# A change to a kernel

A Trainium2 kernel in Tile for eight cores. Each change is traced through the code before it is run; then its result is given, and at the end why.

## The inputs

From the reference program:

~~~python
kernel_name = 'mk_metaformer_d1_conv_nchw256_r4_f57372'
_drawn_inputs = setup_float32
def setup_float32(seed: int=0):
    np.random.seed(seed)
    _w = jnp.asarray
    def _rec_inputs():
        import jax
        import jax.numpy as jnp
        _gk = jax.random.key(0)
        x = -7.109e-05 + 0.9999 * jax.random.normal(jax.random.fold_in(_gk, 1), (16, 64, 32, 32), jnp.float32)
        return x
    x = _rec_inputs()
    def _L0_conv_setup():
        import jax, jax.numpy as jnp
        import numpy as np
        B, C, H, W_ = (16, 64, 32, 32)
        key = jax.random.key(0)
        k1, k2 = jax.random.split(key)
        x = jax.random.normal(k1, (B, C, H, W_), dtype=jnp.float32)
        Wm = jax.random.normal(k2, (C, C), dtype=jnp.float32) * (1.0 / np.sqrt(C))
        b = jnp.zeros((C,), dtype=jnp.float32)
        return {'x': x, 'W': Wm, 'b': b}
    _L0_conv_all = _L0_conv_setup()
    _L0_conv_in = {k: v for k, v in _L0_conv_all.items() if k in ('W', 'b')}
    del _L0_conv_all
    def _L0_ffn_setup():
        import math
        import jax, jax.numpy as jnp
        import numpy as np
        CAPACITY_FACTOR = 1.25
        key = jax.random.key(0)
        ks = jax.random.split(key, 5)
        B, L, D, F, E = (8, 2048, 64, 256, 8)
        h = jax.random.normal(ks[0], (B, L, D), dtype=jnp.float32)
        gate_w = jax.random.normal(ks[1], (D, E), dtype=jnp.float32) * 0.02
        gate_b = jnp.zeros((E,), dtype=jnp.float32)
        w1 = jax.random.normal(ks[2], (E, D, F), dtype=jnp.float32) * (1.0 / math.sqrt(D))
        b1 = jnp.zeros((E, F), dtype=jnp.float32)
        w2 = jax.random.normal(ks[3], (E, F, D), dtype=jnp.float32) * (1.0 / math.sqrt(F))
        b2 = jnp.zeros((E, D), dtype=jnp.float32)
        return {'h': h, 'gate_w': gate_w, 'gate_b': gate_b, 'w1': w1, 'b1': b1, 'w2': w2, 'b2': b2}
    _L0_ffn_all = _L0_ffn_setup()
    _L0_ffn_in = {k: v for k, v in _L0_ffn_all.items() if k in ('gate_w', 'gate_b', 'w1', 'b1', 'w2', 'b2')}
    del _L0_ffn_all
    return {'x': x, 'L0_conv_W': _L0_conv_in['W'], 'L0_conv_b': _L0_conv_in['b'], 'L0_ffn_gate_w': _L0_ffn_in['gate_w'], 'L0_ffn_gate_b': _L0_ffn_in['gate_b'], 'L0_ffn_w1': _L0_ffn_in['w1'], 'L0_ffn_b1': _L0_ffn_in['b1'], 'L0_ffn_w2': _L0_ffn_in['w2'], 'L0_ffn_b2': _L0_ffn_in['b2']}
def setup_float32(seed=0):
    import zlib
    import numpy as np
    out = dict(_drawn_inputs(seed))
    spreads = {'L0_conv_b': (0.0, 0.529),
     'L0_ffn_gate_b': (0.0, 0.1),
     'L0_ffn_b1': (0.0, 0.8),
     'L0_ffn_b2': (0.0, 0.8)}
    factors = {}
    for name, (base, spread) in spreads.items():
        noise = np.random.default_rng([zlib.crc32(name.encode()), seed]).standard_normal(out[name].shape)
        drawn = base * np.exp(spread * noise) if base else spread * noise
        out[name] = jnp.asarray(drawn.astype(out[name].dtype))
    for name, factor in factors.items():
        out[name] = (out[name] * factor).astype(out[name].dtype)
    return out
def setup_inputs():
    return {k: jnp.asarray(v).astype(jnp.bfloat16) for k, v in setup_float32(0).items()}
~~~

## The kernel

This version passes the check below.

~~~python
import numpy as np
import ml_dtypes
from concourse import mybir, bass
from concourse.libnrt import (
    PhysicalAddress,
    get_dma_mask_from_physical,
    logical_to_physical_core_id,
)
CAP = 2560.0
def input_shard_spec():
    return {"x": (("core_a", "core_b", "hbm"), None, None, None)}
def _consts():
    I64 = np.eye(64)
    J64 = np.ones((64, 64))
    C = I64 - J64 / 64.0
    Z = np.zeros((64, 64))
    cm = np.block([[C, Z], [Z, C]])
    dup0 = np.block([[C, C], [Z, Z]])
    dup1 = np.block([[Z, Z], [C, C]])
    blk = np.block([[J64, Z], [Z, J64]]) / 64.0
    ident = np.eye(128)
    p = np.arange(128)
    tri = (p[:, None] < p[None, :]).astype(np.float64)
    e = p % 8
    s = (p // 8 % 2) * 8 + p // 16
    trs = ((s[:, None] < s[None, :]) & (e[:, None] == e[None, :])).astype(np.float64)
    etot = (e[:, None] == np.arange(8)[None, :]).astype(np.float64)
    blk2 = np.zeros((128, 2))
    blk2[:64, 0] = 1 / 64.0
    blk2[64:, 1] = 1 / 64.0
    bm16 = np.zeros((128, 16))
    bm16[:64, :8] = 1
    bm16[64:, 8:] = 1
    sums = np.block([[Z, I64, Z], [Z, I64, Z]])
    sel = np.zeros((16, 2, 4, 128))
    for b in range(2):
        for j in range(4):
            for l in range(2):
                sel[b * 8 + 2 * j + l, b, j, l * 64:(l + 1) * 64] = 1.0
    sel = sel.reshape(16, 1024)
    ramp = np.tile(np.arange(8, 0, -1)[None, :], (128, 1))
    ones = np.ones((128, 1))
    dI = np.concatenate([I64, I64], axis=0)
    a = np.concatenate([cm, dI, blk2, bm16, blk, ident, ramp, ones, dup0, dup1], axis=1)
    b = np.concatenate([tri, trs, etot, sums], axis=1)
    bf = ml_dtypes.bfloat16
    return a.astype(bf), b.astype(bf), sel.astype(bf)
def kernel(tc, ins, outs):
    nc = tc.nc
    bf = mybir.dt.bfloat16
    f32 = mybir.dt.float32
    ALU = mybir.AluOpType
    ACT = mybir.ActivationFunctionType
    AX = mybir.AxisListType
    V, S, G, T = nc.vector, nc.scalar, nc.gpsimd, nc.tensor
    ca_np, cb_np, sel_np = _consts()
    ca_d = nc.inline_tensor(ca_np, name="ca")
    cb_d = nc.inline_tensor(cb_np, name="cb")
    sel_d = nc.inline_tensor(sel_np, name="sel")
    lt = np.zeros((8, 64), np.float32)
    for r in range(8):
        lt[r, : 8 * r] = 1.0
    lt_d = nc.inline_tensor(lt, name="lt")
    with (
        tc.sbuf_pool(name="sbuf", bufs=1) as sb,
        tc.psum_pool(name="ps", bufs=1) as pp,
        tc.tile_pool(name="dr", bufs=1, space=bass.MemoryType.DRAM) as dr,
    ):
        def tl(name, shape, dt=bf):
            return sb.tile(shape, dt, name=name)
        cnt = [0]
        def bank(b, shape, dt=f32):
            cnt[0] += 1
            return pp.tile(shape, dt, name=f"b{b}_{cnt[0]}", offset=b * 2048)
        ENG = mybir.EngineType
        with tc.manual_schedule(engines={ENG.PE, ENG.Activation, ENG.DVE, ENG.Pool, ENG.SP}):
            _body(tc, ins, outs, tl, bank, pp, dr, ca_d, cb_d, sel_d, lt_d, ca_np.shape[1], cb_np.shape[1])
def _body(tc, ins, outs, tl, bank, pp, dr, ca_d, cb_d, sel_d, lt_d, NA, NB):
    nc = tc.nc
    bf = mybir.dt.bfloat16
    f32 = mybir.dt.float32
    ALU = mybir.AluOpType
    ACT = mybir.ActivationFunctionType
    AX = mybir.AxisListType
    V, S, G, T = nc.vector, nc.scalar, nc.gpsimd, nc.tensor
    HS = (0, 1)
    def mm(out, lhsT, rhs, start=True, stop=True):
        T.matmul(out, lhsT, rhs, start=start, stop=stop)
    def tt(out, in0, in1, op):
        V.tensor_tensor(out=out, in0=in0, in1=in1, op=op)
    xsrc = ins["x"][:, :, :, :].rearrange("b c h w -> (b c) (h w)")
    x = [tl(f"x{h}", [128, 512]) for h in HS]
    NC = 210
    ca = tl("ca_sb", [128, NA - NC])
    cmt = tl("cmt", [128, NC])
    cb = tl("cb_sb", [128, NB])
    wg = tl("wg", [64, 73])
    gbb = tl("gbb", [128, 8])
    b1r = tl("b1r", [8, 256])
    sel = tl("sel_sb", [16, 1024])
    b2p = tl("b2p", [128, 128])
    oti = [tl(f"oti{h}", [128, 512]) for h in HS]
    w1 = tl("w1", [128, 4, 256])
    w2 = tl("w2", [128, 2, 8, 64])
    ltm = tl("ltm", [1, 64], f32)
    land = [tl(f"land{q}", [128, 8, 256]) for q in range(5)]
    W, gw = ins["L0_conv_W"], ins["L0_ffn_gate_w"]
    cbv = ins["L0_conv_b"][:].rearrange("(c o) -> c o", o=1)
    b1, b2 = ins["L0_ffn_b1"], ins["L0_ffn_b2"]
    nc.sync.dma_start(out=cmt[:], in_=ca_d[:, 0:NC])
    nc.scalar.dma_start(out=x[0][:], in_=xsrc[:, 0:512])
    S.preload_act_table_set("natural_log_exp_and_others")
    nc.gpsimd.dma_start(out=wg[:, 64:65], in_=cbv)
    nc.sync.dma_start(out=wg[:, 0:64], in_=W[:, :])
    nc.gpsimd.dma_start(out=wg[:, 65:73], in_=gw[:, :])
    nc.sync.dma_start(out=x[1][:], in_=xsrc[:, 512:1024])
    nc.gpsimd.dma_start(out=gbb[:], in_=ins["L0_ffn_gate_b"][:].rearrange("(o e) -> o e", o=1).broadcast_to([128, 8]))
    nc.sync.dma_start(out=ca[:], in_=ca_d[:, NC:NA])
    G.memset(oti[0][:], 0.0)
    G.memset(b2p[:], 0.0)
    G.memset(oti[1][:], 0.0)
    nc.sync.dma_start(out=w1[:], in_=ins["L0_ffn_w1"][:, :, :].rearrange("(j l) c f -> (l c) j f", l=2))
    nc.sync.dma_start(out=b1r[:], in_=b1[:, :])
    nc.sync.dma_start(out=sel[:], in_=sel_d[:, :])
    nc.sync.dma_start(out=cb[:], in_=cb_d[:, :])
    for k in range(2):
        nc.sync.dma_start(out=w2[:, k], in_=ins["L0_ffn_w2"][:, k * 128:(k + 1) * 128, :].rearrange("e f d -> f e d"))
    for b in range(2):
        nc.sync.dma_start(out=b2p[16 + 8 * b:24 + 8 * b, 64 * b:64 * b + 64], in_=b2[:, :])
    pid = nc.sync.partition_id()
    nc.sync.dma_start(out=ltm[:], in_=lt_d[bass.ds(pid, 1), :])
    otd = [dr.tile([2, 2, 8, 256], bf, name=f"otd{h}") for h in HS]
    def cutter(t):
        o = [0]
        def cut(n):
            a = t[:, o[0]:o[0] + n]
            o[0] += n
            return a
        return cut
    cut = cutter(cmt)
    cm, dI, blk2, bm16 = [cut(n) for n in (128, 64, 2, 16)]
    cut = cutter(ca)
    blk, ident, ramp, ones1, dup = [cut(n) for n in (128, 128, 8, 1, 256)]
    cut = cutter(cb)
    tri, trs, etot, sums = [cut(n) for n in (128, 128, 8, 192)]
    wt = tl("wt", [128, 256])
    V.memset(wt[:], 0.0)
    e6 = tl("e6", [128, 1], f32)
    V.memset(e6[:], 1e-6)
    e5 = tl("e5", [128, 1], f32)
    V.memset(e5[:], 1e-5)
    onesf = tl("onesf", [1, 128], f32)
    V.memset(onesf[:], 1.0)
    cmf = tl("cmf", [128, 128], f32)
    PH = [slice(64 * b, 64 * b + 64) for b in range(2)]
    XC = [bank(h, [128, 512]) for h in HS]
    sq = [tl(f"sq{h}", [128, 512]) for h in HS]
    wbs = {}
    def warm(bk, n, c=128):
        if bk not in wbs:
            wbs[bk] = bank(bk, [128, 256])
        for _ in range(n):
            mm(wbs[bk][:, 0:c], wt[:, 0:128], wt[:, 0:c])
    warm(3, 11, 256)
    warm(3, 1, 200)
    xr = bank(5, [128, 64])
    dW = bank(6, [128, 64])
    nbp = bank(4, [128, 1])
    gwp = bank(7, [128, 8])
    for b in range(2):
        mm(xr[PH[b]], x[0][PH[b], 0:1].broadcast_to([64, 64]), cm[PH[b], PH[b]])
    for b in range(2):
        mm(dW[PH[b]], dI[0:64], wg[:, 0:64])
    for b in range(2):
        mm(nbp[PH[b]], dI[0:64], wg[:, 64:65])
    for b in range(2):
        mm(gwp[PH[b]], cm[0:64, 0:64], wg[:, 65:73])
    for h in HS:
        mm(XC[h][:], cm, x[h][:])
    Ws = tl("Ws", [128, 64], f32)
    V.tensor_copy(out=Ws[:], in_=dW[:])
    zj = tl("zj", [128, 2, 64], f32)
    gs = tl("gs", [128, 8], f32)
    vz, zn, rs0, eg, g, lz, nb, eg1 = [gs[:, k:k + 1] for k in range(8)]
    S.activation(zj[:, 0], xr[:], ACT.Square, scale=0.125, accum_out=vz)
    S.activation(lz, vz, ACT.Ln, bias=e6[:])
    S.activation(rs0, lz, ACT.Exp, scale=-0.5)
    V.tensor_scalar(out=nb, in0=nbp[:], scalar1=-1.0, scalar2=None, op0=ALU.mult)
    V.scalar_tensor_tensor(out=zj[:, 1], in0=xr[:], scalar=-1.0, in1=Ws[:], op0=ALU.mult, op1=ALU.mult, accum_out=zn)
    S.activation(eg, zn, ACT.Exp, scale=rs0, bias=nb)
    for h in HS:
        S.activation(sq[h][:], XC[h][:], ACT.Square)
    gwc = tl("gwc", [128, 18], f32)
    gwh = tl("gwh", [128, 2, 16])
    gbf = tl("gbf", [128, 8], f32)
    V.tensor_copy(out=gwc[:, 16:18], in_=blk2)
    b2e = lambda a: a.rearrange("p (b e) -> p b e", b=2)
    tt(b2e(gwc[:, 0:16]), gwp[:].unsqueeze(1).broadcast_to([128, 2, 8]), b2e(bm16), ALU.mult)
    V.tensor_copy(out=cmf[:], in_=cm)
    V.tensor_copy(out=gwh[:, 0], in_=gwc[:, 0:16])
    tt(gwh[:, 1], gwc[:, 0:16], gwh[:, 0], ALU.subtract)
    V.tensor_scalar(out=eg1, in0=eg, scalar1=1.0, scalar2=None, op0=ALU.add)
    V.reciprocal(out=g, in_=eg1)
    GQ = tl("GQ", [128, 18], f32)
    V.tensor_scalar(out=GQ[:], in0=gwc[:], scalar1=g, scalar2=None, op0=ALU.mult)
    rsq = tl("rsq", [128, 4])
    V.tensor_scalar(out=rsq[:, 0:2], in0=GQ[:, 16:18], scalar1=2.0, scalar2=None, op0=ALU.mult)
    V.tensor_scalar(out=rsq[:, 2:4], in0=GQ[:, 16:18], scalar1=g, scalar2=None, op0=ALU.mult)
    G.tensor_scalar(out=b1r[:], in0=b1r[:], scalar1=1 / 64.0, scalar2=None, op0=ALU.mult)
    gdup = tl("gdup", [128, 256])
    V.tensor_scalar(out=gdup[:], in0=dup, scalar1=g, scalar2=None, op0=ALU.mult)
    V.tensor_copy(out=gbf[:], in_=gbb[:])
    xtile = lambda t: x[t // 4][:, (t % 4) * 128:(t % 4 + 1) * 128]
    stile = lambda t: sq[t // 4][:, (t % 4) * 128:(t % 4 + 1) * 128]
    warm(3, 4)
    TE = bank(4, [128, 8, 18])
    for t in range(8):
        mm(TE[:, t, 0:16], xtile(t), gwh[:, 0], True, False)
        mm(TE[:, t, 0:16], xtile(t), gwh[:, 1], False, True)
    for t in range(4):
        mm(TE[:, t, 16:18], stile(t), blk2)
    qp = bank(5, [128, 18])
    mm(qp[:], cmf[:], GQ[:])
    for t in range(4, 8):
        mm(TE[:, t, 16:18], stile(t), blk2)
    VB = [bank(2 + h, [128, 512]) for h in HS]
    mm(VB[0][:], blk, sq[0][:])
    gqh = tl("gqh", [128, 2, 18])
    V.tensor_copy(out=gqh[:, 0], in_=qp[:])
    tt(gqh[:, 1], qp[:], gqh[:, 0], ALU.subtract)
    TL = bank(6, [128, 8, 22])
    for t in range(8):
        mm(TL[:, t, 18:22], stile(t), rsq[:])
    warm(3, 4)
    for t in range(8):
        mm(TL[:, t, 0:18], xtile(t), gqh[:, 0], True, False)
        mm(TL[:, t, 0:18], xtile(t), gqh[:, 1], False, True)
    mm(VB[1][:], blk, sq[1][:])
    sm = lambda n, dt=f32: tl(n, [128, 8, 2], dt)
    lv, cc1, ss1, lv2, r2 = [sm(n) for n in ("lv", "cc1", "ss1", "lv2", "r2")]
    sq2 = sm("sq2", bf)
    RR = tl("RR", [128, 8, 3, 2], f32)
    W6 = tl("W6", [128, 8, 3, 2], f32)
    hm2 = lambda n, dt=f32: [tl(f"{n}{h}", [128, 4, 2], dt) for h in HS]
    mx, pr, gm = hm2("mx"), hm2("pr"), hm2("gm", bf)
    s8 = lambda n, dt=f32: [tl(f"{n}{h}", [128, 4, 2, 8], dt) for h in HS]
    L, E_ = s8("L"), s8("E")
    Gm = s8("Gm", bf)
    OO = [tl(f"OO{h}", [128, 4, 32]) for h in HS]
    OH = tl("OH", [128, 8, 16])
    bc = lambda a: a.unsqueeze(3).broadcast_to([128, 4, 2, 8])
    f16 = lambda a: a.rearrange("p t b e -> p (t b) e")
    f2 = lambda a: a.rearrange("p t k b -> p t (k b)")
    ts = lambda h: slice(4 * h, 4 * h + 4)
    lnv = [tl(f"lnv{h}", [128, 512], f32) for h in HS]
    Rb = [tl(f"Rb{h}", [128, 512]) for h in HS]
    t1 = [tl(f"t1{h}", [128, 512]) for h in HS]
    S.activation(lv[:], TE[:, :, 16:18], ACT.Ln, bias=e6[:])
    S.activation(RR[:, :, 0:2], lv[:].unsqueeze(2).broadcast_to([128, 8, 2, 2]), ACT.Exp, scale=-0.5)
    S.activation(RR[:, :, 2], lv[:], ACT.Exp, scale=-1.0)
    S.activation(lnv[0][:], VB[0][:], ACT.Ln, bias=e6[:])
    S.activation(Rb[0][:], lnv[0][:], ACT.Exp, scale=-0.5)
    tt(f2(W6[:]), TL[:, :, 16:22], f2(RR[:]), ALU.mult)
    for h in HS:
        tt(L[h][:], TL[:, ts(h), 0:16].rearrange("p t (b e) -> p t b e", b=2), bc(RR[:, ts(h), 0]), ALU.mult)
        if h == 0:
            tt(cc1[:], W6[:, :, 0], W6[:, :, 0], ALU.mult)
            tt(ss1[:], W6[:, :, 1], W6[:, :, 2], ALU.add)
    tt(cc1[:], TE[:, :, 16:18], cc1[:], ALU.subtract)
    tt(L[0][:], TE[:, ts(0), 0:16].rearrange("p t (b e) -> p t b e", b=2), L[0][:], ALU.add)
    tt(ss1[:], ss1[:], cc1[:], ALU.add)
    tt(L[1][:], TE[:, ts(1), 0:16].rearrange("p t (b e) -> p t b e", b=2), L[1][:], ALU.add)
    S.activation(lv2[:], ss1[:], ACT.Ln, bias=e5[:])
    S.activation(r2[:], lv2[:], ACT.Exp, scale=-0.5)
    S.activation(sq2[:], lv2[:], ACT.Exp, scale=0.5)
    S.activation(lnv[1][:], VB[1][:], ACT.Ln, bias=e6[:])
    S.activation(Rb[1][:], lnv[1][:], ACT.Exp, scale=-0.5)
    tt(t1[0][:], XC[0][:], Rb[0][:], ALU.mult)
    wc = tl("wc", [128, 4, 256])
    def mkw(k, bk):
        wp = bank(bk, [128, 2, 256])
        mm(wp[:].rearrange("p j f -> p (j f)"), cm, w1[:, 2 * k:2 * k + 2].rearrange("p j f -> p (j f)"), True, False)
        for j in range(2):
            mm(wp[:, j], sel[0:8, (2 * k + j) * 128:(2 * k + j + 1) * 128], b1r[:], False, j == 1)
        S.activation(wc[:, 2 * k:2 * k + 2], wp[:], ACT.Copy)
    hdt = [tl(f"hd{h}", [128, 2, 2, 256]) for h in HS]
    hd = [hdt[q // 2][:, q % 2].rearrange("p b t -> p (b t)") for q in range(4)]
    qs = lambda q: slice((q % 2) * 256, (q % 2) * 256 + 256)
    HB = (7, 2, 0, 6)
    hp = [bank(HB[k], [128, 512]) for k in range(4)]
    def hdx(h, bs=(0, 1)):
        for b in bs:
            mm(hp[2 * h + b][:], dup[:, b * 128:(b + 1) * 128], x[h][:], True, False)
    def hds(h, b):
        for t in range(4):
            mm(hp[2 * h + b][:, t * 128:(t + 1) * 128], sq2[:, 4 * h + t, b:b + 1].broadcast_to([128, 128]), ident, False, False)
    def hdg(h, b):
        mm(hp[2 * h + b][:], gdup[:, b * 128:(b + 1) * 128], t1[h][:], False, True)
    def hde(h, bs=(0, 1)):
        for b in bs:
            S.activation(hdt[h][:, :, b], hp[2 * h + b][:].rearrange("p (q t) -> p q t", q=2), ACT.Copy)
    mkw(0, 5)
    hdx(0)
    mkw(1, 6)
    for b in range(2):
        hds(0, b)
        hdg(0, b)
    hde(0)
    hdx(1, (0,))
    hds(1, 0)
    ov = lambda h, k: OO[h][:, :, 16 * k:16 * k + 16].rearrange("p t (b e) -> p t b e", b=2)
    for h in HS:
        tt(L[h][:], L[h][:], bc(r2[:, ts(h)]), ALU.mult)
    for h in HS:
        tt(f16(L[h][:]), f16(L[h][:]), gbf[:].unsqueeze(1).broadcast_to([128, 8, 8]), ALU.add)
    for h in HS:
        V.tensor_reduce(out=mx[h][:], in_=L[h][:], axis=AX.X, op=ALU.max)
    for h in HS:
        tt(L[h][:], L[h][:], bc(mx[h][:]), ALU.subtract)
    for h in HS:
        V.scalar_tensor_tensor(out=f16(Gm[h][:]), in0=f16(L[h][:]), scalar=0.0, in1=ramp.unsqueeze(1).broadcast_to([128, 8, 8]), op0=ALU.is_ge, op1=ALU.mult)
    for h in HS:
        V.tensor_reduce(out=gm[h][:], in_=Gm[h][:], axis=AX.X, op=ALU.max)
    for h in HS:
        tt(ov(h, 0), Gm[h][:], bc(gm[h][:]), ALU.is_equal)
    M = [tl(f"M{q}", [128, 2, 4, 256]) for q in range(4)]
    xm = [tl(f"xm{i}", [128, 4, 512]) for i in range(2)]
    pb = bank(3, [128, 1024], bf)
    pot = pb[:, 0:512]
    pc = pb[:, 512:544].bitcast(f32)
    csp, tp = pc[:, 0:1], pc[:, 8:16]
    def tr(h, n, tiles=(0, 1, 2, 3)):
        for t in tiles:
            T.transpose(pot[0:n, t * 128:(t + 1) * 128], OO[h][:, t, 0:n], ident)
    def mkot(h):
        for q in range(2):
            if h or q:
                nc.sync.dma_start(
                    out=otd[h][q].rearrange("l r t -> r l t"),
                    in_=oti[h][0:16, q * 256:(q + 1) * 256])
        for q in (2 * h, 2 * h + 1):
            if q:
                for l in range(2):
                    nc.sync.dma_start(
                        out=M[q][64 * l:64 * l + 64].rearrange("c b j t -> c (b j t)"),
                        in_=otd[h][q % 2, l].rearrange("r t -> (r t)").unsqueeze(0).broadcast_to([64, 2048]))
    tr(0, 16)
    hdx(1, (1,))
    hds(1, 1)
    G.tensor_tensor(out=ov(0, 1), in0=ov(0, 0), in1=bc(sq2[:, ts(0)]), op=ALU.mult)
    tt(t1[1][:, 0:256], XC[1][:, 0:256], Rb[1][:, 0:256], ALU.mult)
    V.tensor_copy(out=oti[0][0:16, 0:256], in_=pot[0:16, 0:256])
    tt(t1[1][:, 256:512], XC[1][:, 256:512], Rb[1][:, 256:512], ALU.mult)
    V.tensor_copy(out=oti[0][0:16, 256:512], in_=pot[0:16, 256:512])
    mkot(0)
    for h in HS:
        S.activation(E_[h][:], L[h][:], ACT.Exp)
    for h in HS:
        V.tensor_copy(out=OH[:, ts(h)], in_=OO[h][:, :, 0:16])
    OHf = OH[:].rearrange("p t k -> p (t k)")
    csb = tl("csb", [128, 1])
    csB = csb[:].broadcast_to([128, 128])
    PMB = (5, 1, 4, 2)
    pm = [bank(PMB[j], [128, 2, 256]) for j in range(4)]
    for j in range(4):
        for b in range(2):
            mm(pm[j][:, b], sel[:, (b * 4 + j) * 128:(b * 4 + j + 1) * 128], oti[0][0:16, 0:256])
    mm(csp, OHf, ones1)
    fl = lambda a: a[:].rearrange("p a b -> p (a b)")
    pay = tl("pay", [1, 8], f32)
    z0 = bank(7, [128, 512])
    def z0mm(j):
        mm(z0[:], wc[:, j, 0:128], xm[0][:, j], j == 0, j == 3)
    M0c = lambda j: S.activation(M[0][:, :, j], pm[j][:], ACT.Copy)
    xm0 = lambda j: tt(xm[0][:, j].rearrange("p (b t) -> p b t", b=2), M[0][:, :, j], hdt[0][:, 0], ALU.mult)
    tt(xm[0][:, 0], fl(pm[0]), hd[0], ALU.mult)
    V.tensor_copy(out=csb[:], in_=csp)
    z0mm(0)
    mm(tp, csB, etot)
    hdg(1, 0)
    M0c(1)
    xm0(1)
    V.tensor_copy(out=pay[:], in_=tp[0:1, :])
    z0mm(1)
    hdg(1, 1)
    M0c(2)
    xm0(2)
    z0mm(2)
    tr(1, 16)
    M0c(3)
    xm0(3)
    z0mm(3)
    M0c(0)
    hde(1, (0,))
    V.tensor_copy(out=oti[1][0:16, :], in_=pot[0:16, :])
    mkot(1)
    for h in HS:
        V.tensor_reduce(out=pr[h][:], in_=E_[h][:], axis=AX.X, op=ALU.add)
    for h in HS:
        V.reciprocal(out=pr[h][:], in_=pr[h][:])
    for h in HS:
        tt(pr[h][:], pr[h][:], r2[:, ts(h)], ALU.mult)
    hm = [[tl(f"hm{i}{f}", [128, 512]) for f in range(2)] for i in range(2)]
    ym = [[tl(f"ym{i}{b}", [128, 4, 256]) for b in range(2)] for i in range(2)]
    ys = [[tl(f"ys{i}{b}", [128, 2, 256]) for b in range(2)] for i in range(2)]
    yb = [tl(f"yb{b}", [128, 4, 256]) for b in range(2)]
    tmp = [tl(f"tmp{i}", [128, 256], f32) for i in range(2)]
    outq = [tl(f"outq{q}", [128, 256]) for q in range(5)]
    pkc = tl("pkc", [128, 512])
    x1 = [tl(f"x1{h}", [128, 512], f32) for h in HS]
    def ffn_x(q):
        for k in range(2):
            ks = slice(2 * k, 2 * k + 2)
            tt(xm[q % 2][:, ks].rearrange("p j (b t) -> p b j t", b=2), M[q][:, :, ks], hdt[q // 2][:, q % 2].unsqueeze(2).broadcast_to([128, 2, 2, 256]), ALU.mult)
    def ffn_a(q):
        i = q % 2
        for f in range(2):
            z = bank(f, [128, 512]) if q or f else z0
            for j in range(4 if q or f else 0):
                mm(z[:], wc[:, j, f * 128:(f + 1) * 128], xm[i][:, j], j == 0, j == 3)
            S.activation(hm[i][f][:], z[:], ACT.Relu)
            if q == 0 and f == 0:
                hde(1, (1,))
    Y = {}
    def ffn_b(q, b):
        ffn_y(q, b)
        ffn_m(q, b)
    ORD = ((0, 0), (0, 2), (1, 0), (0, 1), (1, 1), (1, 2), (0, 3), (1, 3))
    def ffn_y(q, b, part=ORD):
        i = q % 2
        bs = slice(b * 256, (b + 1) * 256)
        bk = 2 + 2 * (b if q else 1 - b)
        if (q, b) not in Y:
            Y[q, b] = [bank(bk + k, [128, 2, 256]) for k in range(2)]
        y = Y[q, b]
        for k, j in part:
            mm(y[j // 2][:, j % 2], w2[:, k, 2 * j:2 * j + 2, :].rearrange("p e d -> p (e d)"), hm[i][k][:, bs], k == 0, k == 1)
    def ffn_m(q, b, ks=(0, 1), direct=False, mid=()):
        i = q % 2
        y, m = Y[q, b], ym[i][b]
        for k in ks:
            k2 = slice(2 * k, 2 * k + 2)
            src = y[k][:]
            if not direct:
                src = yb[b][:, k2]
                S.activation(src, y[k][:], ACT.Copy)
            tt(m[:, k2], src, M[q][:, b, k2], ALU.mult)
            if mid:
                mid.pop(0)()
        if q < 3:
            tt(ys[i][b][:], m[:, 0:2], m[:, 2:4], ALU.add)
            if mid:
                mid.pop(0)()
            tt(ys[i][b][:, 0], ys[i][b][:, 0], ys[i][b][:, 1], ALU.add)
    def ffn_c(q):
        i = q % 2
        py = bank(7, [128, 256])
        mm(py[:], b2p[:], oti[q // 2][:, qs(q)], True, False)
        for b in range(2):
            mm(py[:], sums[:, 64 - 64 * b:192 - 64 * b], ys[i][b][:, 0], False, b == 1)
        if q < 2:
            tt(tmp[i][:], py[:], pkc[:, qs(q)], ALU.mult)
            G.tensor_tensor(out=outq[q][:], in0=tmp[i][:], in1=x1[0][:, qs(q)], op=ALU.add)
        else:
            tt(outq[q][:], py[:], x1[1][:, qs(q)], ALU.add)
    def ffn_last():
        q, i = 3, 1
        py = [bank(7 - b, [128, 256]) for b in range(2)]
        def part(b, js):
            for j in js:
                mm(py[b][:], sums[:, 64 - 64 * b:192 - 64 * b], ym[i][b][:, j], False, j == 1)
        def fin(b):
            ps = slice(64 * b, 64 * b + 64)
            tt(outq[q + b][ps], py[b][ps], x1[1][ps, qs(q)], ALU.add)
        for b in range(2):
            mm(py[b][:], b2p[:], oti[1][:, qs(q)], True, False)
        ffn_m(q, 0, (1,), True)
        part(0, (2, 3))
        ffn_m(q, 0, (0,))
        part(0, (0, 1))
        ffn_m(q, 1, (1,), True)
        part(1, (2, 3))
        ffn_m(q, 1, (0,))
        part(1, (0, 1))
        fin(0)
        fin(1)
    ffn_a(0)
    every = tl("every", [1, 8, 8], f32)
    with tc.collective(replica_groups=[list(range(8))], shared_outs=[every[:], *[l[:] for l in land]], sems=7) as cc:
        cc.remote_dma_broadcast_einops(every[:], pay[:], remote_sem=cc.sems[0], repeat="R p f -> S p R f")
        cc.wait_inc(cc.sems[0], 16, acquire=[every[:]])
        for h in HS:
            xg = tl(f"xg{h}", [128, 512])
            V.tensor_scalar(out=xg[:], in0=t1[h][:], scalar1=g, scalar2=None, op0=ALU.mult)
            G.tensor_tensor(out=x1[h][:], in0=xg[:], in1=x[h][:], op=ALU.add)
        masked = tl("masked", [1, 8, 8], f32)
        base = tl("base", [1, 8], f32)
        tt(masked[:], every[:], ltm[:].rearrange("p (r e) -> p r e", r=8), ALU.mult)
        V.tensor_reduce(out=base[:], in_=masked[:].rearrange("p r e -> p e r"), axis=AX.X, op=ALU.add)
        ffn_x(1)
        for p in (ORD[:2], ORD[2:]):
            for b in range(2):
                ffn_y(0, b, p)
        rkp = bank(7, [128, 16, 8])
        rkf = rkp[:].rearrange("p s e -> p (s e)")
        mm(rkf, tri, OHf, True, False)
        mm(rkf, csB, trs, False, False)
        mm(rkp[:], onesf[:], base[:].unsqueeze(1).broadcast_to([1, 16, 8]), False, True)
        p3 = bank(6, [128, 1024], bf)
        for t in range(4):
            T.transpose(p3[0:32, t * 128:(t + 1) * 128], OO[0][:, t, 0:32], ident)
        rk = tl("rk", [128, 16, 8], f32)
        pos = tl("pos", [128, 16], f32)
        pk = [tl(f"pk{h}", [128, 4, 2]) for h in HS]
        ffn_m(0, 0, mid=[
            lambda: tt(rk[:], rkp[:], OHf.rearrange("p (s e) -> p s e", e=8), ALU.mult),
            lambda: V.tensor_reduce(out=pos[:], in_=rk[:], axis=AX.X, op=ALU.add)])
        for h in (1, 0):
            V.scalar_tensor_tensor(out=pk[h][:], in0=pos[:].rearrange("p (t b) -> p t b", b=2)[:, ts(h)], scalar=CAP, in1=pr[h][:], op0=ALU.is_lt, op1=ALU.mult)
        pkx = tl("pkx", [128, 4, 2, 64])
        G.tensor_copy(out=pkx[:], in_=pk[0][:].unsqueeze(3).broadcast_to([128, 4, 2, 64]))
        ffn_m(0, 1)
        S.activation(oti[0][0:32, :], p3[0:32, 0:512], ACT.Copy)
        sp = tl("sp", [128, 4, 2])
        G.tensor_tensor(out=sp[:], in0=pk[1][:], in1=sq2[:, ts(1)], op=ALU.mult)
        G.tensor_tensor(out=ov(1, 1), in0=ov(1, 0), in1=bc(sp[:]), op=ALU.mult)
        def mkpk():
            pkp = bank(6, [128, 512])
            for t in range(4):
                mm(pkp[:, t * 128:(t + 1) * 128], pkx[:, t].rearrange("p b d -> p (b d)"), ident)
            S.activation(pkc[:], pkp[:], ACT.Copy)
        def pkhd(q):
            pd = bank(0, [128, 2, 256])
            for b in range(2):
                for t in range(2):
                    mm(pd[:, b, t * 128:(t + 1) * 128], pk[1][:, 2 * (q % 2) + t, b:b + 1].broadcast_to([128, 128]), ident)
            tt(hdt[1][:, q % 2], pd[:], hdt[1][:, q % 2], ALU.mult)
        def oti1():
            p2 = bank(6, [128, 1024], bf)
            for t in range(4):
                T.transpose(p2[0:32, t * 128:(t + 1) * 128], OO[1][:, t, 0:32], ident)
            S.activation(oti[1][0:32, :], p2[0:32, 0:512], ACT.Copy)
        od = outs[0][:, :, :, :].rearrange("(r b) c h w -> (b c) r (h w)", b=2)
        def ship(*parts):
            ets = [mybir.EngineType.Pool, mybir.EngineType.SP] + [mybir.EngineType.Activation] * (len(parts) > 1)
            for arm in tc.SwitchCoreId(ets, n=128):
                rank = arm.logical % 8
                phys = lambda rr: logical_to_physical_core_id(arm.logical - rank + rr, arm.node_id_4, trn_type="TRN2")
                root = phys(0)
                mask = lambda rr: get_dma_mask_from_physical(phys(rr), root)
                if rank:
                    pa = PhysicalAddress.from_phys(root, node_id=arm.node_id_4)
                    n = bin(mask(rank)).count("1")
                    for k, o in enumerate(parts):
                        ps = PS[o]
                        cc.remote_dma(land[o][ps, rank], outq[o][ps], remote_sem=cc.sems[1 + o], pid=pa.pnc, routing_id=pa.rid, dma_engine_mask=mask(rank), local_sem=cc.sems[6])
                    cc.wait_inc(cc.sems[6], n * len(parts), acquire_for_writing=[outq[o][PS[o]] for o in parts], block_collective=True)
                else:
                    tot = sum(bin(mask(rr)).count("1") for rr in range(1, 8))
                    cc.wait_entry_barrier(synchronizes=[land[o][:] for o in parts])
                    engs = (nc.sync, nc.scalar)
                    for k, o in enumerate(parts):
                        ps, cs = PS[o], CS[o]
                        engs[k].dma_start(out=od[ps, 0, cs], in_=outq[o][ps])
                    for k, o in enumerate(parts):
                        ps, cs = PS[o], CS[o]
                        cc.wait_inc(cc.sems[1 + o], tot, acquire=[land[o][ps]])
                        engs[k].dma_start(out=od[ps, 1:8, cs], in_=land[o][ps, 1:8])
        PS = [slice(0, 128)] * 3 + [slice(0, 64), slice(64, 128)]
        CS = [slice(256 * o, 256 * o + 256) for o in (0, 1, 2, 3, 3)]
        ffn_a(1)
        pkhd(2)
        ffn_x(2)
        ffn_y(1, 0)
        mkpk()
        ffn_c(0)
        ship(0)
        ffn_m(1, 0)
        ffn_y(1, 1)
        oti1()
        ffn_m(1, 1)
        ffn_a(2)
        pkhd(3)
        ffn_c(1)
        ship(1)
        ffn_x(3)
        ffn_b(2, 0)
        ffn_b(2, 1)
        ffn_a(3)
        ffn_c(2)
        ship(2)
        ffn_y(3, 0)
        ffn_y(3, 1)
        ffn_last()
        ship(3, 4)
~~~

## The check

Each version is built for the chip and then run in the instruction-level simulator with its race detector on. The run must end, and the outputs must be finite and agree with the reference within bounds. A version can fail by a data race, a semaphore race, a deadlock, NaN or inf, wrong values, a read of memory that it has not written, or a refusal by the build. The simulator fills memory that was never written with NaN and refuses most reads of bytes that still belong to an earlier tile. Tile gives a tile its slot at its first write; tiles of one tag take their slots in the order in which the code first writes them, while other ready work may be reordered; a deadlock over slots is found when the kernel is built.

## Change 1, to the kernel above

~~~diff
--- before.py
+++ after.py
@@ -96,8 +96,8 @@
     cb = tl("cb_sb", [128, NB])
     wg = tl("wg", [64, 73])
     gbb = tl("gbb", [128, 8])
-    b1r = tl("b1r", [8, 256])
-    sel = tl("sel_sb", [16, 1024])
+    b1r = tl("b1r", [128, 256])
+    sel = tl("sel_sb", [128, 1024])
     b2p = tl("b2p", [128, 128])
     oti = [tl(f"oti{h}", [128, 512]) for h in HS]
     w1 = tl("w1", [128, 4, 256])
@@ -107,6 +107,8 @@
     W, gw = ins["L0_conv_W"], ins["L0_ffn_gate_w"]
     cbv = ins["L0_conv_b"][:].rearrange("(c o) -> c o", o=1)
     b1, b2 = ins["L0_ffn_b1"], ins["L0_ffn_b2"]
+    G.memset(sel[:], 0.0)
+    G.memset(b1r[:], 0.0)
     nc.sync.dma_start(out=cmt[:], in_=ca_d[:, 0:NC])
     nc.scalar.dma_start(out=x[0][:], in_=xsrc[:, 0:512])
     S.preload_act_table_set("natural_log_exp_and_others")
@@ -120,8 +122,8 @@
     G.memset(b2p[:], 0.0)
     G.memset(oti[1][:], 0.0)
     nc.sync.dma_start(out=w1[:], in_=ins["L0_ffn_w1"][:, :, :].rearrange("(j l) c f -> (l c) j f", l=2))
-    nc.sync.dma_start(out=b1r[:], in_=b1[:, :])
-    nc.sync.dma_start(out=sel[:], in_=sel_d[:, :])
+    nc.sync.dma_start(out=b1r[0:8], in_=b1[:, :])
+    nc.sync.dma_start(out=sel[0:16], in_=sel_d[:, :])
     nc.sync.dma_start(out=cb[:], in_=cb_d[:, :])
     for k in range(2):
         nc.sync.dma_start(out=w2[:, k], in_=ins["L0_ffn_w2"][:, k * 128:(k + 1) * 128, :].rearrange("e f d -> f e d"))
@@ -246,7 +248,9 @@
     s8 = lambda n, dt=f32: [tl(f"{n}{h}", [128, 4, 2, 8], dt) for h in HS]
     L, E_ = s8("L"), s8("E")
     Gm = s8("Gm", bf)
-    OO = [tl(f"OO{h}", [128, 4, 32]) for h in HS]
+    OO = [tl(f"OO{h}", [128, 4, 128]) for h in HS]
+    for h in HS:
+        G.memset(OO[h][:], 0.0)
     OH = tl("OH", [128, 8, 16])
     bc = lambda a: a.unsqueeze(3).broadcast_to([128, 4, 2, 8])
     f16 = lambda a: a.rearrange("p t b e -> p (t b) e")
@@ -281,7 +285,7 @@
         wp = bank(bk, [128, 2, 256])
         mm(wp[:].rearrange("p j f -> p (j f)"), cm, w1[:, 2 * k:2 * k + 2].rearrange("p j f -> p (j f)"), True, False)
         for j in range(2):
-            mm(wp[:, j], sel[0:8, (2 * k + j) * 128:(2 * k + j + 1) * 128], b1r[:], False, j == 1)
+            mm(wp[:, j], sel[:, (2 * k + j) * 128:(2 * k + j + 1) * 128], b1r[:], False, j == 1)
         S.activation(wc[:, 2 * k:2 * k + 2], wp[:], ACT.Copy)
     hdt = [tl(f"hd{h}", [128, 2, 2, 256]) for h in HS]
     hd = [hdt[q // 2][:, q % 2].rearrange("p b t -> p (b t)") for q in range(4)]
@@ -325,13 +329,11 @@
         tt(ov(h, 0), Gm[h][:], bc(gm[h][:]), ALU.is_equal)
     M = [tl(f"M{q}", [128, 2, 4, 256]) for q in range(4)]
     xm = [tl(f"xm{i}", [128, 4, 512]) for i in range(2)]
-    pb = bank(3, [128, 1024], bf)
-    pot = pb[:, 0:512]
-    pc = pb[:, 512:544].bitcast(f32)
-    csp, tp = pc[:, 0:1], pc[:, 8:16]
-    def tr(h, n, tiles=(0, 1, 2, 3)):
-        for t in tiles:
-            T.transpose(pot[0:n, t * 128:(t + 1) * 128], OO[h][:, t, 0:n], ident)
+    def tr(h):
+        pot = bank(3, [128, 512])
+        for t in range(4):
+            mm(pot[:, t * 128:(t + 1) * 128], OO[h][:, t], ident)
+        return pot
     def mkot(h):
         for q in range(2):
             if h or q:
@@ -344,14 +346,14 @@
                     nc.sync.dma_start(
                         out=M[q][64 * l:64 * l + 64].rearrange("c b j t -> c (b j t)"),
                         in_=otd[h][q % 2, l].rearrange("r t -> (r t)").unsqueeze(0).broadcast_to([64, 2048]))
-    tr(0, 16)
+    pot0 = tr(0)
     hdx(1, (1,))
     hds(1, 1)
     G.tensor_tensor(out=ov(0, 1), in0=ov(0, 0), in1=bc(sq2[:, ts(0)]), op=ALU.mult)
     tt(t1[1][:, 0:256], XC[1][:, 0:256], Rb[1][:, 0:256], ALU.mult)
-    V.tensor_copy(out=oti[0][0:16, 0:256], in_=pot[0:16, 0:256])
+    V.tensor_copy(out=oti[0][0:16, 0:256], in_=pot0[0:16, 0:256])
     tt(t1[1][:, 256:512], XC[1][:, 256:512], Rb[1][:, 256:512], ALU.mult)
-    V.tensor_copy(out=oti[0][0:16, 256:512], in_=pot[0:16, 256:512])
+    V.tensor_copy(out=oti[0][0:16, 256:512], in_=pot0[0:16, 256:512])
     mkot(0)
     for h in HS:
         S.activation(E_[h][:], L[h][:], ACT.Exp)
@@ -364,7 +366,9 @@
     pm = [bank(PMB[j], [128, 2, 256]) for j in range(4)]
     for j in range(4):
         for b in range(2):
-            mm(pm[j][:, b], sel[:, (b * 4 + j) * 128:(b * 4 + j + 1) * 128], oti[0][0:16, 0:256])
+            mm(pm[j][:, b], sel[:, (b * 4 + j) * 128:(b * 4 + j + 1) * 128], oti[0][:, 0:256])
+    pc = bank(3, [128, 16])
+    csp, tp = pc[:, 0:1], pc[:, 8:16]
     mm(csp, OHf, ones1)
     fl = lambda a: a[:].rearrange("p a b -> p (a b)")
     pay = tl("pay", [1, 8], f32)
@@ -386,14 +390,11 @@
     M0c(2)
     xm0(2)
     z0mm(2)
-    tr(1, 16)
     M0c(3)
     xm0(3)
     z0mm(3)
     M0c(0)
     hde(1, (0,))
-    V.tensor_copy(out=oti[1][0:16, :], in_=pot[0:16, :])
-    mkot(1)
     for h in HS:
         V.tensor_reduce(out=pr[h][:], in_=E_[h][:], axis=AX.X, op=ALU.add)
     for h in HS:
@@ -451,13 +452,20 @@
             tt(ys[i][b][:], m[:, 0:2], m[:, 2:4], ALU.add)
             if mid:
                 mid.pop(0)()
-            tt(ys[i][b][:, 0], ys[i][b][:, 0], ys[i][b][:, 1], ALU.add)
+            if b == 0 or q == 0:
+                tt(ys[i][b][:, 0], ys[i][b][:, 0], ys[i][b][:, 1], ALU.add)
+    PY = {}
+    def ffn_c1(q):
+        i = q % 2
+        PY[q] = py = bank(7, [128, 256])
+        mm(py[:], b2p[:], oti[q // 2][:, qs(q)], True, False)
+        mm(py[:], sums[:, 64:192], ys[i][0][:, 0], False, False)
     def ffn_c(q):
         i = q % 2
-        py = bank(7, [128, 256])
-        mm(py[:], b2p[:], oti[q // 2][:, qs(q)], True, False)
-        for b in range(2):
-            mm(py[:], sums[:, 64 - 64 * b:192 - 64 * b], ys[i][b][:, 0], False, b == 1)
+        py = PY[q]
+        n = 1 if q == 0 else 2
+        for k in range(n):
+            mm(py[:], sums[:, 0:128], ys[i][1][:, k], False, k == n - 1)
         if q < 2:
             tt(tmp[i][:], py[:], pkc[:, qs(q)], ALU.mult)
             G.tensor_tensor(out=outq[q][:], in0=tmp[i][:], in1=x1[0][:, qs(q)], op=ALU.add)
@@ -498,17 +506,21 @@
         tt(masked[:], every[:], ltm[:].rearrange("p (r e) -> p r e", r=8), ALU.mult)
         V.tensor_reduce(out=base[:], in_=masked[:].rearrange("p r e -> p e r"), axis=AX.X, op=ALU.add)
         ffn_x(1)
-        for p in (ORD[:2], ORD[2:]):
-            for b in range(2):
-                ffn_y(0, b, p)
+        for b in range(2):
+            ffn_y(0, b, ORD[:2])
+        pot1 = tr(1)
+        for b in range(2):
+            ffn_y(0, b, ORD[2:])
+        V.tensor_copy(out=oti[1][0:16, :], in_=pot1[0:16, :])
+        mkot(1)
         rkp = bank(7, [128, 16, 8])
         rkf = rkp[:].rearrange("p s e -> p (s e)")
         mm(rkf, tri, OHf, True, False)
         mm(rkf, csB, trs, False, False)
         mm(rkp[:], onesf[:], base[:].unsqueeze(1).broadcast_to([1, 16, 8]), False, True)
-        p3 = bank(6, [128, 1024], bf)
+        p3 = bank(6, [128, 512])
         for t in range(4):
-            T.transpose(p3[0:32, t * 128:(t + 1) * 128], OO[0][:, t, 0:32], ident)
+            mm(p3[:, t * 128:(t + 1) * 128], OO[0][:, t], ident)
         rk = tl("rk", [128, 16, 8], f32)
         pos = tl("pos", [128, 16], f32)
         pk = [tl(f"pk{h}", [128, 4, 2]) for h in HS]
@@ -520,7 +532,7 @@
         pkx = tl("pkx", [128, 4, 2, 64])
         G.tensor_copy(out=pkx[:], in_=pk[0][:].unsqueeze(3).broadcast_to([128, 4, 2, 64]))
         ffn_m(0, 1)
-        S.activation(oti[0][0:32, :], p3[0:32, 0:512], ACT.Copy)
+        S.activation(oti[0][0:32, :], p3[0:32, :], ACT.Copy)
         sp = tl("sp", [128, 4, 2])
         G.tensor_tensor(out=sp[:], in0=pk[1][:], in1=sq2[:, ts(1)], op=ALU.mult)
         G.tensor_tensor(out=ov(1, 1), in0=ov(1, 0), in1=bc(sp[:]), op=ALU.mult)
@@ -536,10 +548,10 @@
                     mm(pd[:, b, t * 128:(t + 1) * 128], pk[1][:, 2 * (q % 2) + t, b:b + 1].broadcast_to([128, 128]), ident)
             tt(hdt[1][:, q % 2], pd[:], hdt[1][:, q % 2], ALU.mult)
         def oti1():
-            p2 = bank(6, [128, 1024], bf)
+            p2 = bank(6, [128, 512])
             for t in range(4):
-                T.transpose(p2[0:32, t * 128:(t + 1) * 128], OO[1][:, t, 0:32], ident)
-            S.activation(oti[1][0:32, :], p2[0:32, 0:512], ACT.Copy)
+                mm(p2[:, t * 128:(t + 1) * 128], OO[1][:, t], ident)
+            S.activation(oti[1][0:32, :], p2[0:32, :], ACT.Copy)
         od = outs[0][:, :, :, :].rearrange("(r b) c h w -> (b c) r (h w)", b=2)
         def ship(*parts):
             ets = [mybir.EngineType.Pool, mybir.EngineType.SP] + [mybir.EngineType.Activation] * (len(parts) > 1)
@@ -571,25 +583,31 @@
         ffn_a(1)
         pkhd(2)
         ffn_x(2)
+        mkpk()
         ffn_y(1, 0)
-        mkpk()
+        ffn_c1(0)
         ffn_c(0)
         ship(0)
         ffn_m(1, 0)
         ffn_y(1, 1)
-        oti1()
         ffn_m(1, 1)
         ffn_a(2)
         pkhd(3)
+        ffn_c1(1)
+        ffn_y(2, 0, ORD[:2])
         ffn_c(1)
         ship(1)
         ffn_x(3)
-        ffn_b(2, 0)
+        ffn_y(2, 0, ORD[2:])
+        ffn_m(2, 0)
         ffn_b(2, 1)
+        oti1()
         ffn_a(3)
+        ffn_c1(2)
+        ffn_y(3, 0, ORD[:2])
         ffn_c(2)
         ship(2)
-        ffn_y(3, 0)
+        ffn_y(3, 0, ORD[2:])
         ffn_y(3, 1)
         ffn_last()
         ship(3, 4)
~~~

### Trace

1. Hunks in order.
 - `b1r` becomes [128, 256] and `sel` [128, 1024]. Both get a Pool memset first, then DMAs into `b1r[0:8]` and `sel[0:16]`.
 - `OO` goes from [128,4,32] to [128,4,128], with Pool memsets.
 - `mkw` uses all 128 partitions of `sel` and `b1r`.
 - `pb` (bank 3, shared by `pot`, `csp`, `tp`) is dropped. `tr(h)` now makes a fresh fp32 bank 3 tile [128,512] and uses identity matmuls.
 - `pot0 = tr(0)`; its copies are renamed.
 - The `pm` matmuls use all of `oti[0]`; `pc = bank(3, [128, 16])` is made after them.
 - `tr(1,16)`, the `oti[1]` copy and `mkot(1)` leave the `z0` section.
 - `ffn_m` skips the last add for b=1, q>0. `ffn_c` is split into `ffn_c1` and `ffn_c`, with bank 7 kept in `PY`.
 - After the collective begins: `ffn_y(0,b,ORD[:2])` for both b, `pot1 = tr(1)`, `ffn_y(0,b,ORD[2:])`, the copy, `mkot(1)`.
 - `p3` and `p2` become fp32 bank 6 tiles fed by matmuls.
 - `mkpk` and `oti1` move, and the `ffn_y(2,0)` and `ffn_y(3,0)` parts are split around `ffn_c`.

2. `sel` and `b1r`: who writes rows 8..127 and 16..127? `G.memset(sel[:], 0.0)` and `G.memset(b1r[:], 0.0)` come first, and the DMAs overwrite rows 0:8 and 0:16. Tile orders these overlapping writes. `G.tensor_scalar(out=b1r[:]...)` scales zeros to zeros. In `mkw`, `sel` rows 8..15 may be nonzero (b=1 rows), but for column blocks 0..3 the builder sets `sel[b * 8 + ..., b, j]`, so b=0 columns have only rows 0..7, and `b1r` is zero there anyway. The product is unchanged.

3. `OO`: does the memset come after a write? It stands where `OO` is created, before `tt(ov(h, 0), ...)`. Columns 32..127 stay zero and 16..31 are zero until `ov(h,1)`. Growth is 2 x 768 B per partition, so no space sum is needed. `tr(0)` reads all columns before the Pool write of `ov(0,1)` in program order, so that write waits as a write after read.

4. Matmul instead of transpose: `mm(pot[:, 128 t ..], OO[h][:, t], ident)` gives OO.T times I, the same transpose, in fp32. The values are 0/1 or bf16 values, so they are kept. Each start flag clears the bank's written bits but not its data (the Trainium skill, PSUM page), and the four column groups are each single matmuls, so none accumulates across that clear. The output is fp32 and one bank, and the operands are bf16 SBUF: legal.

5. `pm` with `oti[0][:, 0:256]`: rows 16..127 come from `G.memset(oti[0][:], 0.0)`; rows 0:16 come from the copy. `sel` rows above 15 are zero. It closes.

6. Bank 3, first part. Order: warm tile, then `VB[1]` (bank 3, read by `lnv[1]`), then `pot0`, then `pc`. The last reads of `pot0` are the two `V.tensor_copy` lines, before `mm(csp, ...)`. `pc` is last read by `pay`, and nothing writes `pot` in the `z0` section any more. Each tile is finished in program order before the next begins.

7. Bank 3, second part. Which banks does `Y[0, b]` take? `bk = 2 + 2 * (b if q else 1 - b)`. For q=0, b=0: bk = 4, banks 4 and 5. For q=0, b=1: bk = 2, banks 2 and 3. `Y[0,1][1]` is therefore a [128,2,256] fp32 tile, 2048 bytes, all of bank 3.

8. Run the new loop. `ORD[:2]` is ((0,0),(0,2)).
 - b=0: j=0 writes `y[0][:,0]` in bank 4; j=2 writes `y[1][:,0]` in bank 5.
 - b=1: j=0 writes `y[0][:,0]` in bank 2; j=2 writes `y[1][:,0]` in bank 3. This is the first write of `Y[0,1][1]`, which now owns bank 3.
 - `pot1 = tr(1)` makes `bank(3, [128, 512])`, again 2048 bytes at offset 3*2048, and its first matmul writes it.
 - `ORD[2:]`, b=1: (1,2), (0,3) and (1,3) write `y[1]` in bank 3 once more, and `ffn_m(0, 1)` reads it on the Activation queue later still.
 So two live tiles want the same bank, and the earlier one has accessors on both sides of the later one's life.

9. Can `pot1` get its place? Its first write needs the release of `Y[0,1][1]`, which depends on every accessor of that tile, among them the PE matmuls (1,2), (0,3) and (1,3) of `ORD[2:]` for b=1 and the copy of `y[1]` in `ffn_m(0,1)`. Those matmuls stand after `tr(1)` on PE, and the body runs under `tc.manual_schedule` with `ENG.PE` in its engine set, so PE keeps the written order. The matmuls wait behind `tr(1)`, and `tr(1)` waits for their tile's release. That is a cycle.

10. Does anything break the cycle? Could `pot1` be a smaller area, or is b=1 perhaps in banks 4 and 5? `pot1` is 512 fp32, the full bank, and the order b=0 to 4/5, b=1 to 2/3 applies exactly because q is 0. In the old text `pot` was long finished before `Y[0,1]` began, so the old order never interleaved them. If placement did go through, `tr(1)`'s start flags would clear the bits of `y[1][:,0]`, its data would overwrite the partial sum of j=2, and later reads would touch another tile's bytes. No reading leaves the result right.

11. Remaining places.
 - `ys`: for q=1 and q=2, b=1, the two rows are both multiplied by `sums[:, 0:128]`, with n = 2; for q=0 the add is kept and n = 1. Sums agree.
 - `ffn_c1(q)` runs before `ffn_c(q)` on bank 7 with nothing else in bank 7 between; `rkp` was read in `ffn_m(0,0)`.
 - `ffn_y(2,0)` and `ffn_y(3,0)` use banks 2 and 3, while `ffn_c` uses bank 7, so those splits are clean. `Y[1,0]` is read by `ffn_m(1,0)` before `Y[2,0]` begins.
 - Bank 6: `p3` is read by the `oti[0]` activation before `mkpk`; `pkp` is read before `oti1`; `ffn_last` follows. Clean.
 - `oti1` precedes `ffn_c1(2)`, the first reader of scaled `oti[1]`. `mkot(1)` precedes `ffn_x(2)`, which reads `M[2]`.
 - Semaphores of the collective are untouched.

12. Weighing: the bank 3 interleaving of `pot1` within the life of `Y[0,1][1]` lies on the fixed PE order and holds for every run. Tile finds such a cycle over slots while building, so the forecast is a deadlock. Less likely, with fixed offsets treated otherwise, it would appear as a read of another tile's bytes or wrong values. All other new accesses close.

Verdict before the run: it deadlocks (chance of passing: 4 in 100).

### Result

The version deadlocked.

~~~text
concourse.bass_interp.DeadlockException: Deadlock detected!
Tile b3_31_517 (needed by I-518, InstMatmult from kernel.py::88) is waiting for a slot of tag 'offset=6144 bytes=2048 bufs=1 align_bytes=32' of pool 'ps' (bufs=1); all of that tag's slots are held by b3_30_514.
If the tiles on a line above must be live at the same time, raise bufs= for their tag or give some of them another tag.
If tiles on the same bytes must be live at the same time, give one of them other bytes, for example with offset= or a larger ring window.
Core 0, ins I-519, InstMatmult from kernel.py::88 deadlocked waiting for instruction I-518, InstMatmult from kernel.py::88 to start in instruction I-519
Core 0, ins I-520, InstMatmult from kernel.py::88 deadlocked waiting for instruction I-519, InstMatmult from kernel.py::88 to start in instruction I-520
~~~

## Trying a fix

Steps 8 and 9 found this: `b3_31_517` at `offset=6144` is `pot1`, its first matmul is I-518, and the holder `b3_30_514` is `Y[0, 1][1]`. The repair needs another bank for `tr(1)`; bank 0 is idle until `ffn_a(1)`, so the interleaving stays.

~~~diff
--- before.py
+++ after.py
@@ -331,5 +331,5 @@
     xm = [tl(f"xm{i}", [128, 4, 512]) for i in range(2)]
     def tr(h):
-        pot = bank(3, [128, 512])
+        pot = bank(3 - 3 * h, [128, 512])
         for t in range(4):
             mm(pot[:, t * 128:(t + 1) * 128], OO[h][:, t], ident)
~~~

`tr(0)` keeps bank 3 and `tr(1)` takes bank 0. Its former tile `hp[2]` is last read in `hde(1, (0,))`; the next, `z` in `ffn_a(1)`, waits for the `pot1` copy, which needs nothing later. Banks 2 to 5 hold `Y[0, b]` undisturbed, and the other split `ffn_y` calls overlap only banks 6 and 7. The remaining risk is a second fault hidden behind the build failure, such as in the delayed `mkot(1)` or the split sums, though both close by reading. Chance of passing: 88 in 100.

The patched version passed the check.

The pass confirms that bank 0 is free for `pot1` and that no second fault stops the check; the patched version was not run on a chip. The patch cures the fault and gives up neither the interleaving nor another part of the change.

Two phrases need correction. "overlap only banks 6 and 7": the later split `ffn_y` calls enclose `ffn_c` in bank 7 alone. "needs another bank": calling `tr(1)` before both loops would also break the cycle, without the interleaving.

## Why change 1 failed

Tile frees a fixed-offset slot only after the last accessor of the tile that holds it. Of overlapping tiles, the one written first keeps the bytes, and the next must wait.

The old order protected bank 3: `pb` was last read by the `oti[1]` copy, whose code stood before any `ffn_y(0, 1)` matmul. The change moved the transposes and that copy past the first write of `Y[0, 1][1]`.

On a chip. The build stops while the instructions are being ordered, so no program exists and nothing reaches a chip.

The trace in hindsight. The forecast was right, and by the real cause. Steps 7 to 9 decided it: the bank of `Y[0, 1][1]`, its first write by (0, 2), and the fixed PE order.

Step 10's branch about overwritten partial sums never arises, since no placement is made. The result settles whether a fixed-offset tile waits for its slot or shares the bytes: it waits. The pass of the patched version supports the closures of steps 2 to 5 and 11 in the simulator.

To carry over. When an accumulation is split in two and another PSUM tile is written between the parts on the same fixed-order engine, compute the bank of every tile still open and check that the inserted tile uses none of them.
